# A change to a kernel

A Trainium2 kernel in raw Bass. Each change is traced through the code before it is run; then its result is given, and at the end why.

## The inputs

From the reference program:

~~~python
kernel_name = 'mk_adj_resnorm_d1_adj_r2_79a59b'
_drawn_inputs = setup_inputs
def setup_inputs(seed: int=0):
    np.random.seed(seed)
    _w = jnp.asarray
    def _rec_inputs():
        import jax
        import jax.numpy as jnp
        _gk = jax.random.key(seed)
        x = -0.0005963 + 1.001 * jax.random.normal(jax.random.fold_in(_gk, 1), (16, 512, 384), jnp.float32)
        _a = jax.random.bernoulli(jax.random.fold_in(_gk, 2), 0.03125, (16, 512, 512))
        _a = jnp.logical_or(_a, jnp.swapaxes(_a, -1, -2))
        _a = jnp.logical_or(_a, jnp.eye(512, dtype=bool))
        adj = _a
        return (x, adj)
    x, adj = _rec_inputs()
    def _L0_gnn_setup():
        import jax, jax.numpy as jnp
        import numpy as np
        ATT_HEAD = 12
        IN_DIM = 384
        OUT_DIM = IN_DIM // ATT_HEAD
        LEAKY_ALPHA = 0.2
        B, N = (8, 256)
        key = jax.random.key(seed)
        ks = jax.random.split(key, 8)
        feat_in = jax.random.normal(ks[0], (B, N, IN_DIM), dtype=jnp.float32)
        adj = jax.random.randint(ks[1], (B, N, N), 0, 2) > 0
        lim_W = float(np.sqrt(6.0 / (IN_DIM + OUT_DIM)))
        W = jax.random.uniform(ks[2], (ATT_HEAD, IN_DIM, OUT_DIM), minval=-lim_W, maxval=lim_W, dtype=jnp.float32)
        b = jnp.zeros((OUT_DIM,), dtype=jnp.float32)
        lim_w = float(np.sqrt(6.0 / (OUT_DIM + 1)))
        w_src = jax.random.uniform(ks[3], (ATT_HEAD, OUT_DIM, 1), minval=-lim_w, maxval=lim_w, dtype=jnp.float32)
        w_dst = jax.random.uniform(ks[4], (ATT_HEAD, OUT_DIM, 1), minval=-lim_w, maxval=lim_w, dtype=jnp.float32)
        std_H = float(np.sqrt(2.0 / (IN_DIM + IN_DIM)))
        H_w = jax.random.normal(ks[5], (IN_DIM, IN_DIM), dtype=jnp.float32) * std_H
        H_b = jax.random.normal(ks[6], (IN_DIM,), dtype=jnp.float32) * 0.01
        return {'feat_in': feat_in, 'adj': adj, 'W': W, 'b': b, 'w_src': w_src, 'w_dst': w_dst, 'H_w': H_w, 'H_b': H_b}
    _L0_gnn_all = _L0_gnn_setup()
    _L0_gnn_in = {k: v for k, v in _L0_gnn_all.items() if k in ('W', 'b', 'w_src', 'w_dst', 'H_w', 'H_b')}
    del _L0_gnn_all
    return {'x': x, 'adj': adj, 'L0_gnn_W': _L0_gnn_in['W'], 'L0_gnn_b': _L0_gnn_in['b'], 'L0_gnn_w_src': _L0_gnn_in['w_src'], 'L0_gnn_w_dst': _L0_gnn_in['w_dst'], 'L0_gnn_H_w': _L0_gnn_in['H_w'], 'L0_gnn_H_b': _L0_gnn_in['H_b']}
def setup_inputs(seed=0):
    import zlib
    import numpy as np
    out = dict(_drawn_inputs(seed))
    spreads = {'L0_gnn_b': (0.0, 0.1)}
    factors = {'L0_gnn_H_b': 35.675}
    for name, (base, spread) in spreads.items():
        noise = np.random.default_rng([zlib.crc32(name.encode()), seed]).standard_normal(out[name].shape)
        drawn = base * np.exp(spread * noise) if base else spread * noise
        out[name] = jnp.asarray(drawn.astype(out[name].dtype))
    for name, factor in factors.items():
        out[name] = (out[name] * factor).astype(out[name].dtype)
    return out
~~~

## The kernel

This version passes the check below. Parts that the changes do not touch are left out, as marked.

~~~python
import concourse.bass as bass
from concourse import mybir
from contextlib import ExitStack
F32 = mybir.dt.float32
F32R = mybir.dt.float32r
BF16 = mybir.dt.bfloat16
U8 = mybir.dt.uint8
ALU = mybir.AluOpType
ACT = mybir.ActivationFunctionType
AX = mybir.AxisListType
P = 128
ALPHA = 0.2
EPS = 1e-5
TINY = 1.2e-38
def gat_layernorm(nc, x, xT, adjT, W, HwT, w_cols, bias, H_b, out):
    B, N, D = x.shape
    E = bias.shape[0]
    H = D // E
    C = N // P
    KD = D // P
    HP = H // 2
    VW = 64
    SLOTS = 16
    SETUP = 18
    NPART = 3
    assert N == 512 and H * E == D and B % 2 == 0
    ctx = ExitStack()
    with ctx:
        def sb(name, shape, dt=F32):
            return ctx.enter_context(nc.sbuf_tensor(name, shape, dt))
        def pb(name):
            return ctx.enter_context(nc.psum_tensor(name, [P, 512], F32))
        def sem(name):
            return ctx.enter_context(nc.semaphore(name))
# ... lines 35 to 38 left out
        adj_in = sb("adj_in", [P, 2, C, N], U8)
        w_hi = sb("w_hi", [P, KD, 2 * D], F32R)
        w_lo = sb("w_lo", [P, KD, 2 * D], F32R)
        score_cols = sb("score_cols", [P, KD, 2])
        score_w = sb("score_w", [P, KD, 2, H])
        bias_row = sb("bias_row", [P, E])
        gate_bias_in = sb("gate_bias_in", [P, D])
        gate_bias = sb("gate_bias", [P, D], F32R)
        gate_bias_sel = sb("gate_bias_sel", [P, P], F32R)
        ident = sb("ident", [P, P])
# ... lines 49 to 56 left out
        h_sb = sb("h_sb", [P, C, D])
        hb_sum = sb("hb_sum", [P, 2, D])
        hb_tot = sb("hb_tot", [P, 2, D])
        th_T = sb("th_T", [P, KD, N])
        sd_ckh = sb("sd", [P, C * 2 * H])
        sd = sd_ckh[:].rearrange("p (c k h) -> p k c h", c=C, k=2)
        d_max_c = sb("d_max_c", [P, P])
# ... lines 64 to 73 left out
        gate_tanh = sb("gate_tanh", [P, C, D])
# ... lines 75 to 90 left out
        HG = [pb("hg0"), pb("hg1")]
        VB = [pb("vb0"), pb("vb1"), pb("vb2"), pb("vb3")]
        OUT = pb("out_T")
        TR = pb("tr0")
        sd_ps = HG[0][:, 0:2 * H * C]
        d_max_T = HG[0][:, P:2 * P]
        d_max = HG[0][:, 2 * P:2 * P + H]
        mean_ps = HG[0][:, 0:D]
        vtp = HG[0][:, 0:N // 2].bitcast(BF16)
        names = """st_last ld_w ld_wg ld_cols ld_rows ld_hb ld_xT ld_x ld_adj0 ld_adj1 st_y
            pool_setup dve_setup
            w_hi_done w_lo_done xhi_done xlo_done h_done hT_done th_done sd_done sd_copied hcopy_done g_done gate_done hb_done hb_sum_done hm_done
            scores mxT_done mxb_done exps_done vtp_done vT_done vals_done
            vb_ready ew_ready ew_free outT_copied tr_done inv_done att_done
            alone_done att1_done x_forms_done gate1_done elu_exp_done elu_done mixed moments rstd_done y_done last_mixed last_y_done""".split()
        S = {n: sem(n) for n in names}
        ld_adj = [S["ld_adj0"], S["ld_adj1"]]
        NSC = 9
        NMO = 2 * C + 2
        x_v = x.rearrange("b (c p) d -> b p c d", p=P)
        xT_v = xT.rearrange("b (k p) n -> b p k n", p=P)
        adj_v = adjT.rearrange("b (c p) n -> b p c n", p=P)
        out_v = out.rearrange("b (c p) d -> b p c d", p=P)
        block = ctx.enter_context(nc.Block())
        def program(eng, step, before=None, after=None):
            if before:
                before()
            step(0, 0, True, False)
            with eng.Fori(0, (B - 4) // 2) as i:
                step(2 * i + 1, 1, False, False)
                step(2 * i + 2, 0, False, False)
            step(B - 3, (B - 3) % 2, False, False)
            step(B - 2, (B - 2) % 2, False, False, False)
            step(B - 1, (B - 1) % 2, False, True, False)
            if after:
                after()
        @block.sync
        def _(sp):
            def before():
                sp.sem_inc(S["st_y"], 16)
                sp.dma_start(w_in[:, :, 0:D], W.rearrange("(k p) n -> p k n", p=P)).then_inc(S["ld_w"], 16)
                sp.dma_start(xT_in[:], xT_v[0]).then_inc(S["ld_xT"], 16)
                sp.dma_start(score_cols[:], w_cols).then_inc(S["ld_cols"], 16)
                sp.dma_start(bias_row[:], bias.rearrange("(o n) -> o n", o=1).broadcast_to([P, E])).then_inc(S["ld_rows"], 16)
                sp.dma_start(w_in[:, :, D:2 * D], HwT.rearrange("(k p) n -> p k n", p=P)).then_inc(S["ld_wg"], 16)
                sp.wait_ge(S["pool_setup"], 1)
                for r in (0, 32):
                    sp.dma_start(gate_bias_in[r:r + 1, :], H_b.rearrange("(o n) -> o n", o=1)).then_inc(S["ld_hb"], 16)
                sp.dma_start(adj_in[:, 0], adj_v[0]).then_inc(ld_adj[0], 16)
                load_xT(1)
# ... lines 141 to 144 left out
            def step(b, q, first, last, ahead=True):
                if not first and not last:
                    sp.wait_ge(S["alone_done"], b + 1)
                if ahead:
                    load_xT(b + 2)
                if not last:
                    sp.dma_start(adj_in[:, 1 - q], adj_v[b + 1]).then_inc(ld_adj[1 - q], 16)
                if not first:
                    sp.wait_ge(S["x_forms_done"], b)
                    sp.wait_ge(S["mixed"], 3 * b + 3)
                sp.dma_start(x_in[:], x_v[b]).then_inc(S["ld_x"], 16)
            def after():
                sp.wait_ge(S["last_y_done"], 2)
                sp.dma_start(out_v[B - 1][:, 2:C], y[:, 2:C]).then_inc(S["st_last"], 16)
                sp.wait_ge(S["st_y"], 16 * B + 16)
                sp.wait_ge(S["st_last"], 16)
            program(sp, step, before, after)
        @block.gpsimd
        def _(pool):
            g = nc.gpsimd
            def before():
# ... lines 166 to 179 left out
                for k in range(NPART):
                    g.affine_select(out=head_sel[:], in_=head_sel[:], compare_op=ALU.not_equal, fill=1.0,
                                    base=-H * k, pattern=[[-1, H], [0, P]],
                                    channel_multiplier=1).then_inc(S["pool_setup"], 1)
                    pool.wait_ge(S["pool_setup"], 12 + k)
                pool.wait_ge(S["ld_cols"], 16)
                g.tensor_scalar(score_w[:], score_cols[:].unsqueeze(3).broadcast_to([P, KD, 2, H]), 1.0, 0.0,
                                ALU.mult, ALU.add).then_inc(S["pool_setup"], 1)
                pool.wait_ge(S["pool_setup"], 15)
                g.affine_select(out=score_w[:], in_=score_w[:], compare_op=ALU.is_ge, fill=0.0, base=0,
                                pattern=[[P, KD], [0, 2], [-E, H]], channel_multiplier=1).then_inc(S["pool_setup"], 1)
                pool.wait_ge(S["pool_setup"], 16)
                g.affine_select(out=score_w[:], in_=score_w[:], compare_op=ALU.is_ge, fill=0.0, base=E - 1,
                                pattern=[[-P, KD], [0, 2], [E, H]], channel_multiplier=-1).then_inc(S["pool_setup"], 1)
                pool.wait_ge(S["ld_rows"], 16)
                g.tensor_scalar(bias_row[:], bias_row[:], 1.0, 1.0, ALU.mult, ALU.add).then_inc(S["pool_setup"], 1)
                pool.wait_ge(S["pool_setup"], SETUP)
                add_bias(0, 0)
                values(0, 0)
                for c in range(C):
                    split_low(1, 1, c)
            def split_low(b, q, c):
                n = slice(c * P, (c + 1) * P)
                pool.wait_ge(S["xhi_done"], C * b + c + 1)
                g.tensor_tensor(xT_lo[:, q, :, n], xT_in[:, :, n], xT_hi[:, q, :, n].bitcast(F32),
                                ALU.subtract).then_inc(S["xlo_done"], 1)
            def add_bias(b, q):
                pool.wait_ge(S["hT_done"], KD * b + KD)
                g.tensor_tensor(h_sb[:].rearrange("p c (h e) -> p (c h) e", e=E), h_sb[:].rearrange("p c (h e) -> p (c h) e", e=E),
                                bias_row[:].unsqueeze(1).broadcast_to([P, C * H, E]), ALU.add).then_inc(S["hb_done"], 1)
                pool.wait_ge(S["hb_done"], b + 1)
                g.tensor_tensor(hb_sum[:], h_sb[:, 0:2], h_sb[:, 2:4], ALU.add).then_inc(S["hb_sum_done"], 1)
                pool.wait_ge(S["hb_sum_done"], 2 * b + 1)
                if not isinstance(b, int) or b > 1:
                    pool.wait_ge(S["hm_done"], b - 1)
                g.tensor_tensor(hb_tot[:, q], hb_sum[:, 0], hb_sum[:, 1], ALU.add).then_inc(S["hb_sum_done"], 1)
            def values(b, q):
                pool.wait_ge(S["exps_done"], 3 * b + 1)
                for c in range(C):
                    o = vals[:, q, c]
                    g.tensor_tensor(o[:, :, 0:E], h_sb[:, c].rearrange("p (h e) -> p h e", e=E),
                                    o[:, :, E:E + 1].broadcast_to([P, H, E]), ALU.mult).then_inc(S["vals_done"], 1)
# ... lines 222 to 225 left out
            def mix(b):
                pool.wait_ge(S["gate1_done"], b + 1)
                pool.wait_ge(S["mixed"], 3 * b + 4)
                g.tensor_tensor(ex[:], gate[:], ex[:], ALU.mult).then_inc(S["mixed"], 1)
                pool.wait_ge(S["mixed"], 3 * b + 5)
                pool.wait_ge(S["st_y"], 16 * b + 16)
                g.tensor_tensor(y[:], x_in[:], ex[:], ALU.add).then_inc(S["mixed"], 1)
            def scale(b):
                pool.wait_ge(S["moments"], NMO * b + NMO)
                g.tensor_tensor(rstd[:], var[:], half[:], ALU.pow).then_inc(S["rstd_done"], 1)
                pool.wait_ge(S["rstd_done"], 2 * b + 1)
                g.tensor_tensor(shift[:], neg_mean[:], rstd[:], ALU.mult).then_inc(S["rstd_done"], 1)
            def step(b, q, first, last, ahead=True):
                if not first:
                    subtract_x(b - 1)
                if not last:
                    add_bias(b + 1, 1 - q)
                if not first:
                    mix(b - 1)
                if not last:
                    values(b + 1, 1 - q)
                if not first:
                    scale(b - 1)
                if ahead:
                    for c in range(C):
                        split_low(b + 2, q, c)
            def after():
                scale(B - 1)
            program(pool, step, before, after)
        @block.scalar
        def _(act):
            a = nc.scalar
            def before():
# ... lines 259 to 262 left out
                act.wait_ge(S["ld_wg"], 16)
                a.activation(w_hi[:, :, D:2 * D], w_in[:, :, D:2 * D], ACT.Copy).then_inc(S["w_hi_done"], 1)
                for c in range(C):
                    features(0, c)
                for k in range(KD):
                    tanh_T(0, k)
                copy_sd(0)
                for c in range(C):
                    split(1, 1, c)
                act.wait_ge(S["dve_setup"], 10)
                exps(0, 0)
                copy_vT(0, 0)
                gates(0, 0)
            def split(b, q, c):
                n = slice(c * P, (c + 1) * P)
                act.wait_ge(S["ld_xT"], 16 * b + 16)
                if not isinstance(b, int) or b > 1:
                    act.wait_ge(S["g_done"], C * (b - 2) + c + 1)
                a.activation(xT_hi[:, q, :, n], xT_in[:, :, n], ACT.Copy).then_inc(S["xhi_done"], 1)
            def features(b, c):
                act.wait_ge(S["h_done"], C * b + c + 1)
                act.wait_ge(S["vals_done"], C * b)
                a.activation(h_sb[:, c], HG[(c + 1) % 2][:, 0:D], ACT.Copy).then_inc(S["hcopy_done"], 1)
            def tanh_T(b, k):
                act.wait_ge(S["hT_done"], KD * b + k + 1)
                act.wait_ge(S["sd_done"], b)
                a.activation(th_T[:, k], HG[(k + 1) % 2][:], ACT.Tanh).then_inc(S["th_done"], 1)
            def copy_sd(b):
                act.wait_ge(S["sd_done"], b + 1)
                act.wait_ge(S["scores"], NSC * b)
                a.activation(sd_ckh[:], sd_ps, ACT.Copy).then_inc(S["sd_copied"], 1)
            def gates(b, c):
                act.wait_ge(S["g_done"], C * b + c + 1)
                act.wait_ge(S["gate1_done"], b)
                a.activation(gate_tanh[:, c], HG[1][:, 0:D], ACT.Tanh, scale=0.5).then_inc(S["gate_done"], 1)
            def exps(b, q):
                act.wait_ge(S["scores"], NSC * b + 3)
                a.activation(vals[:, q, :, :, E], d_rel[:], ACT.Exp, scale=ALPHA).then_inc(S["exps_done"], 1)
                a.activation(u[:, q], d_rel[:], ACT.Exp, scale=1 - ALPHA).then_inc(S["exps_done"], 1)
                act.wait_ge(S["scores"], NSC * b + 5)
                a.activation(v[:], s_exp[:], ACT.Exp).then_inc(S["exps_done"], 1)
            def copy_vT(b, q):
                act.wait_ge(S["vtp_done"], b + 1)
                a.activation(v_T[:, q], vtp, ACT.Copy).then_inc(S["vT_done"], 1)
            def copy_out(b, j):
                act.wait_ge(S["ew_free"], SLOTS + 4 * H * b + 8 * j + 8)
                if j > 1 or not isinstance(b, int) or b:
                    act.wait_ge(S["tr_done"], HP * b + j - 1)
                a.activation(att_T[:, j % 2], OUT[:], ACT.Identity, bias=tiny[:, 0:1]).then_inc(S["outT_copied"], 1)
            def x_forms(b):
                act.wait_ge(S["ld_x"], 16 * b + 16)
                act.wait_ge(S["mixed"], 3 * b + 3)
                a.activation(x_plus1[:], x_in[:], ACT.Identity, bias=plus1[:, 0:1]).then_inc(S["x_forms_done"], 1)
            def gate_quarter(b):
                act.wait_ge(S["gate_done"], C * b + C)
                act.wait_ge(S["mixed"], 3 * b + 2)
                a.activation(gate[:], gate_tanh[:], ACT.Identity, bias=quarter[:, 0:1], scale=0.25).then_inc(S["gate1_done"], 1)
# ... lines 320 to 322 left out
            def normalise(b):
                act.wait_ge(S["rstd_done"], 2 * b + 2)
                for c in range(C):
                    a.activation(y[:, c], y[:, c], ACT.Identity, bias=shift[:, c:c + 1],
                                 scale=rstd[:, c:c + 1]).then_inc(S["y_done"], 1)
                act.wait_ge(S["y_done"], C * b + C)
                act.dma_start(out_v[b], y[:]).then_inc(S["st_y"], 16)
            def step(b, q, first, last, ahead=True):
                if not first:
                    gates(b, 0)
                copy_out(b, 0)
                if not first:
                    elu_exp(b - 1, 1 - q)
                if not last:
                    for c in range(3):
                        features(b + 1, c)
                copy_out(b, 1)
                if not last:
                    features(b + 1, 3)
                    for k in range(KD):
                        tanh_T(b + 1, k)
                copy_out(b, 2)
                if not last:
                    copy_sd(b + 1)
                gates(b, 1)
                copy_out(b, 3)
                if not last:
                    exps(b + 1, 1 - q)
                gates(b, 2)
                if ahead:
                    for c in range(3):
                        split(b + 2, q, c)
                copy_out(b, 4)
                gates(b, 3)
                if ahead:
                    split(b + 2, q, 3)
                if not last:
                    copy_vT(b + 1, 1 - q)
                copy_out(b, 5)
                gate_quarter(b)
                x_forms(b)
                if not first:
                    normalise(b - 1)
            def after():
                act.wait_ge(S["att1_done"], C * B)
                for c in range(C):
                    a.activation(ex[:, c], att[:, (B - 1) % 2, c], ACT.Exp, bias=minus1[:, 0:1]).then_inc(S["elu_exp_done"], 1)
                act.wait_ge(S["rstd_done"], 2 * B)
                for c in range(2):
                    a.activation(y[:, c], y[:, c], ACT.Identity, bias=shift[:, c:c + 1],
                                 scale=rstd[:, c:c + 1]).then_inc(S["y_done"], 1)
                act.wait_ge(S["y_done"], C * (B - 1) + 2)
                act.dma_start(out_v[B - 1][:, 0:2], y[:, 0:2]).then_inc(S["st_y"], 16)
            program(act, step, before, after)
        @block.vector
        def _(dve):
            ve = nc.vector
            def before():
# ... lines 381 to 407 left out
                ve.tensor_tensor(gate_bias[32:33, :], gate_bias_in[32:33, :], gate_bias[32:33, :].bitcast(F32),
                                 ALU.subtract).then_inc(S["dve_setup"], 1)
                dve.wait_ge(S["dve_setup"], 12)
                scores_max(0)
                scores_all_max(0)
                for f in scores_rel(0) + split_v(0):
                    f()
            def sc(b, k):
                dve.wait_ge(S["scores"], NSC * b + k)
            def scores_max(b):
                dve.wait_ge(S["sd_copied"], b + 1)
                ve.tensor_reduce(d_max_c[:, 0:H], sd[:, 1].rearrange("p c h -> p h c"), AX.X, ALU.max).then_inc(S["scores"], 1)
            def scores_all_max(b):
                dve.wait_ge(S["mxT_done"], b + 1)
                ve.tensor_reduce(d_max_r[0:H, :], d_max_T[0:H, :], AX.X, ALU.max).then_inc(S["scores"], 1)
            def scores_rel(b):
                m = d_max.unsqueeze(1).broadcast_to([P, C, H])
                def relative():
                    dve.wait_ge(S["mxb_done"], b + 1)
                    ve.tensor_tensor(d_rel[:], sd[:, 1], m, ALU.subtract).then_inc(S["scores"], 1)
                    ve.tensor_tensor(s_rel[:], sd[:, 0], m, ALU.add).then_inc(S["scores"], 1)
                def exponent():
                    sc(b, 4)
                    ve.tensor_scalar(s_exp[:], s_rel[:], ALPHA - 1, 0.0, ALU.mult, ALU.min).then_inc(S["scores"], 1)
                return [relative, exponent]
# ... lines 433 to 436 left out
                    ve.tensor_copy(v_parts[:, :, 0:H], v[:]).then_inc(S["scores"], 1)
                def rest():
                    sc(b, 6)
                    ve.tensor_tensor(v_rest[:], v[:], v_parts[:, :, 0:H], ALU.subtract).then_inc(S["scores"], 1)
                def middle():
                    sc(b, 7)
                    ve.tensor_copy(v_parts[:, :, H:2 * H], v_rest[:]).then_inc(S["scores"], 1)
# ... lines 444 to 466 left out
                        ve.tensor_scalar(alone[:], t[:, :, 0, E], TINY, None, ALU.is_le).then_inc(S["alone_done"], 1)
# ... lines 468 to 497 left out
            def step(b, q, first, last, ahead=True):
                dve.wait_ge(ld_adj[q], 8 * (b - q) + 16)
                dve.wait_ge(S["exps_done"], 3 * b + 3)
                for j in range(HP):
                    between = {}
                    if j == 1 and not first:
                        between[4] = [lambda: elu(b - 1, 1 - q)]
                    if j == 3 and not last:
                        between[7] = [lambda: scores_max(b + 1)]
                    if j == 4 and not last:
                        between[2] = [lambda: scores_all_max(b + 1)]
                        between |= {i: [f] for i, f in zip((5, 6), scores_rel(b + 1))}
                        between[8] = split_v(b + 1)[:1]
                    if j == 5 and not last:
                        between |= {i + 1: [f] for i, f in enumerate(split_v(b + 1)[1:])}
                    if j == 5 and not first:
                        between[4] = [lambda: aggregate(b - 1)]
                    if j:
# ... lines 516 to 552 left out
        def _(pe):
            te = nc.tensor
            def before():
                te.sem_inc(S["ew_free"], SLOTS)
                pe.wait_ge(S["w_lo_done"], 1)
                for c in range(C):
                    features(0, 0, c)
                pe.wait_ge(S["pool_setup"], SETUP)
                for k in range(KD):
                    transpose_h(0, k)
                score_sums(0)
                max_T(0)
                max_all(0)
                pe.wait_ge(S["w_lo_done"], 2)
                pe.wait_ge(S["dve_setup"], 12)
                gates(0, 0, 0, False)
                transpose_v(0)
                broadcast_v(0, 0, 0)
                broadcast_v(0, 0, 1)
# ... lines 572 to 583 left out
            def features(b, q, c):
                pe.wait_ge(S["xhi_done"], C * b + c + 1)
                pe.wait_ge(S["xlo_done"], C * b + c + 1)
                if isinstance(b, int) and b == 0:
                    if c > 1:
                        pe.wait_ge(S["hcopy_done"], c - 1)
                elif c == 0:
                    pe.wait_ge(S["gate_done"], C * (b - 1) + 1)
                elif c == 1:
                    pe.wait_ge(S["vT_done"], b)
                    if not isinstance(b, int) or b > 1:
                        pe.wait_ge(S["att1_done"], C * (b - 1))
                else:
                    pe.wait_ge(S["hcopy_done"], C * b + c - 1)
                products(HG[(c + 1) % 2], q, c, 0, []).then_inc(S["h_done"], 1)
            def transpose_h(b, k):
                if k == 0:
                    pe.wait_ge(S["hcopy_done"], C * b + C)
                elif k == 2:
                    pe.wait_ge(S["th_done"], KD * b + 1)
                for c in range(C):
                    last = te.transpose(HG[(k + 1) % 2][:, c * P:(c + 1) * P], h_sb[:, c, k * P:(k + 1) * P], ident[:])
                last.then_inc(S["hT_done"], 1)
            def score_sums(b):
                pe.wait_ge(S["th_done"], KD * b + KD)
                for c in range(C):
                    for k in range(KD):
                        last = te.matmul(sd_ps[:, 2 * H * c:2 * H * (c + 1)], th_T[:, k, c * P:(c + 1) * P],
                                         score_w[:, k].rearrange("p s h -> p (s h)"), start=(k == 0), stop=(k == KD - 1))
                last.then_inc(S["sd_done"], 1)
            def max_T(b):
                pe.wait_ge(S["sd_copied"], b + 1)
                pe.wait_ge(S["scores"], NSC * b + 1)
                te.transpose(d_max_T, d_max_c[:], ident[:]).then_inc(S["mxT_done"], 1)
            def max_all(b):
                pe.wait_ge(S["scores"], NSC * b + 2)
                te.matmul(d_max, d_max_r[:, 0:1].broadcast_to([P, P]), ident[:, 0:H],
                          start=True, stop=True).then_inc(S["mxb_done"], 1)
            def gates(b, q, c, tanh_before):
                pe.wait_ge(S["gate_done"], C * b + c)
                if tanh_before:
                    pe.wait_ge(S["th_done"], KD * (b + 1) + KD)
                products(HG[1], q, c, D, [(gate_bias_sel[:], gate_bias[:])]).then_inc(S["g_done"], 1)
            def means(b, q):
                pe.wait_ge(S["hb_sum_done"], 2 * b + 2)
                te.matmul(mean_ps, mean_w[:], hb_tot[:, q], start=True, stop=True).then_inc(S["hm_done"], 1)
            def transpose_v(b):
                pe.wait_ge(S["scores"], NSC * b + NSC)
                for c in range(C):
                    last = te.transpose(vtp[:, c * P:(c + 1) * P], v_parts[:, c], ident_bf[:])
                last.then_inc(S["vtp_done"], 1)
            def broadcast_v(b, q, h):
                if h == 0:
                    pe.wait_ge(S["vT_done"], b + 1)
                if h > 3 or not isinstance(b, int) or b:
                    pe.wait_ge(S["ew_ready"], 4 * H * b + 2 * C * (h // 2 - 2) + 2 * C - 1 + h % 2)
                te.matmul(VB[h % 4][:], head_sel[:, h], v_T[:, q], start=True, stop=True).then_inc(S["vb_ready"], 1)
# ... lines 641 to 654 left out
            def transpose_out(b, j):
                pe.wait_ge(S["outT_copied"], HP * b + j + 1)
                if j > 0 or not isinstance(b, int) or b:
                    pe.wait_ge(S["att_done"], HP * b + j)
                for c in range(C):
                    last = te.transpose(TR[:, c * P:(c + 1) * P], att_T[:, j % 2, c * P:(c + 1) * P], ident[:])
                last.then_inc(S["tr_done"], 1)
            def step(b, q, first, last, ahead=True):
                broadcast_v(b, q, 2)
                if not first:
                    gates(b, q, 0, False)
                    transpose_out(b - 1, HP - 1)
                broadcast_v(b, q, 3)
                if not first:
                    pe.wait_ge(S["vT_done"], b + 1)
                    means(b - 1, 1 - q)
                attend(b, q, 0, last)
                broadcast_v(b, q, 4)
                if not last:
                    features(b + 1, 1 - q, 0)
                transpose_out(b, 0)
                broadcast_v(b, q, 5)
                if not last:
                    features(b + 1, 1 - q, 1)
                    features(b + 1, 1 - q, 2)
                attend(b, q, 1, last)
                broadcast_v(b, q, 6)
                if not last:
                    features(b + 1, 1 - q, 3)
                transpose_out(b, 1)
                broadcast_v(b, q, 7)
                if not last:
                    for k in range(KD):
                        transpose_h(b + 1, k)
                attend(b, q, 2, last)
                broadcast_v(b, q, 8)
                if not last:
                    score_sums(b + 1)
                transpose_out(b, 2)
                broadcast_v(b, q, 9)
                gates(b, q, 1, not last)
                if not last:
                    max_T(b + 1)
                attend(b, q, 3, last)
                broadcast_v(b, q, 10)
                if not last:
                    max_all(b + 1)
                gates(b, q, 2, False)
                transpose_out(b, 3)
                broadcast_v(b, q, 11)
                attend(b, q, 4, last)
                gates(b, q, 3, False)
                transpose_out(b, 4)
                if not last:
                    transpose_v(b + 1)
                attend(b, q, 5, last)
            def after():
                transpose_out(B - 1, HP - 1)
                means(B - 1, (B - 1) % 2)
            program(pe, step, before, after)
def kernel(x, adj, L0_gnn_W, L0_gnn_b, L0_gnn_w_src, L0_gnn_w_dst, L0_gnn_H_w, L0_gnn_H_b):
# ... lines 716 to 718 left out
    x, adj, W = np.asarray(x), np.asarray(adj), np.asarray(L0_gnn_W)
    H, D, E = W.shape
    arrays = {
        "x": x,
        "xT": x.transpose(0, 2, 1),
        "adjT": adj.transpose(0, 2, 1),
        "W": W.transpose(1, 0, 2).reshape(D, H * E),
        "HwT": np.asarray(L0_gnn_H_w).T,
        "w_cols": np.stack([np.asarray(L0_gnn_w_src), np.asarray(L0_gnn_w_dst)]).reshape(2, D // P, P).transpose(2, 1, 0),
        "bias": np.asarray(L0_gnn_b),
        "H_b": np.asarray(L0_gnn_H_b),
    }
    arrays = {f"in_{k}": np.ascontiguousarray(a) for k, a in arrays.items()}
    nc = bacc.Bacc("TRN2", target_bir_lowering=False, num_devices=1)
    args = [nc.dram_tensor(k, a.shape, mybir.dt.from_np(a.dtype), kind="ExternalInput").ap() for k, a in arrays.items()]
    out = nc.dram_tensor("out", x.shape, mybir.dt.from_np(x.dtype), kind="ExternalOutput").ap()
# ... lines 735 to 738 left out
~~~

## The check

Each version is built for the chip and then run in the instruction-level simulator with its race detector on. The run must end, and the outputs must be finite and agree with the reference within bounds. A version can fail by a data race, a semaphore race, a deadlock, NaN or inf, wrong values, a read of memory that it has not written, or a refusal by the build. The simulator fills memory that was never written with NaN and refuses most reads of bytes that still belong to an earlier tile.

## Change 1, to the kernel above

~~~diff
--- before.py
+++ after.py
@@ -12,7 +12,7 @@
 ALPHA = 0.2
 EPS = 1e-5
 TINY = 1.2e-38
-def gat_layernorm(nc, x, xT, adjT, W, HwT, w_cols, bias, H_b, out):
+def gat_layernorm(nc, x, xT, adjT, W, HwT, w_rows, bias, H_b, out):
     B, N, D = x.shape
     E = bias.shape[0]
     H = D // E
@@ -21,7 +21,7 @@
     HP = H // 2
     VW = 64
     SLOTS = 16
-    SETUP = 18
+    SETUP = 15
     NPART = 3
     assert N == 512 and H * E == D and B % 2 == 0
     ctx = ExitStack()
@@ -39,8 +39,7 @@
         adj_in = sb("adj_in", [P, 2, C, N], U8)
         w_hi = sb("w_hi", [P, KD, 2 * D], F32R)
         w_lo = sb("w_lo", [P, KD, 2 * D], F32R)
-        score_cols = sb("score_cols", [P, KD, 2])
-        score_w = sb("score_w", [P, KD, 2, H])
+        score_w = sb("score_w", [P, 2, D])
         bias_row = sb("bias_row", [P, E])
         gate_bias_in = sb("gate_bias_in", [P, D])
         gate_bias = sb("gate_bias", [P, D], F32R)
@@ -57,7 +56,8 @@
         h_sb = sb("h_sb", [P, C, D])
         hb_sum = sb("hb_sum", [P, 2, D])
         hb_tot = sb("hb_tot", [P, 2, D])
-        th_T = sb("th_T", [P, KD, N])
+        th = sb("th", [P, C, D])
+        th_w = sb("th_w", [P, 2, 2, D])
         sd_ckh = sb("sd", [P, C * 2 * H])
         sd = sd_ckh[:].rearrange("p (c k h) -> p k c h", c=C, k=2)
         d_max_c = sb("d_max_c", [P, P])
@@ -92,14 +92,14 @@
         VB = [pb("vb0"), pb("vb1"), pb("vb2"), pb("vb3")]
         OUT = pb("out_T")
         TR = pb("tr0")
-        sd_ps = HG[0][:, 0:2 * H * C]
+        G_BANK = [HG[1], HG[0], HG[1], HG[1]]
         d_max_T = HG[0][:, P:2 * P]
         d_max = HG[0][:, 2 * P:2 * P + H]
         mean_ps = HG[0][:, 0:D]
         vtp = HG[0][:, 0:N // 2].bitcast(BF16)
         names = """st_last ld_w ld_wg ld_cols ld_rows ld_hb ld_xT ld_x ld_adj0 ld_adj1 st_y
             pool_setup dve_setup
-            w_hi_done w_lo_done xhi_done xlo_done h_done hT_done th_done sd_done sd_copied hcopy_done g_done gate_done hb_done hb_sum_done hm_done
+            w_hi_done w_lo_done xhi_done xlo_done h_done th_done thw_done sd_done hcopy_done g_done gate_done hb_done hb_sum_done hm_done
             scores mxT_done mxb_done exps_done vtp_done vT_done vals_done
             vb_ready ew_ready ew_free outT_copied tr_done inv_done att_done
             alone_done att1_done x_forms_done gate1_done elu_exp_done elu_done mixed moments rstd_done y_done last_mixed last_y_done""".split()
@@ -116,10 +116,10 @@
             if before:
                 before()
             step(0, 0, True, False)
+            step(1, 1, False, False)
             with eng.Fori(0, (B - 4) // 2) as i:
-                step(2 * i + 1, 1, False, False)
                 step(2 * i + 2, 0, False, False)
-            step(B - 3, (B - 3) % 2, False, False)
+                step(2 * i + 3, 1, False, False)
             step(B - 2, (B - 2) % 2, False, False, False)
             step(B - 1, (B - 1) % 2, False, True, False)
             if after:
@@ -130,7 +130,7 @@
                 sp.sem_inc(S["st_y"], 16)
                 sp.dma_start(w_in[:, :, 0:D], W.rearrange("(k p) n -> p k n", p=P)).then_inc(S["ld_w"], 16)
                 sp.dma_start(xT_in[:], xT_v[0]).then_inc(S["ld_xT"], 16)
-                sp.dma_start(score_cols[:], w_cols).then_inc(S["ld_cols"], 16)
+                sp.dma_start(score_w[:], w_rows.rearrange("(o s) n -> o s n", o=1).broadcast_to([P, 2, D])).then_inc(S["ld_cols"], 16)
                 sp.dma_start(bias_row[:], bias.rearrange("(o n) -> o n", o=1).broadcast_to([P, E])).then_inc(S["ld_rows"], 16)
                 sp.dma_start(w_in[:, :, D:2 * D], HwT.rearrange("(k p) n -> p k n", p=P)).then_inc(S["ld_wg"], 16)
                 sp.wait_ge(S["pool_setup"], 1)
@@ -182,29 +182,29 @@
                                     base=-H * k, pattern=[[-1, H], [0, P]],
                                     channel_multiplier=1).then_inc(S["pool_setup"], 1)
                     pool.wait_ge(S["pool_setup"], 12 + k)
-                pool.wait_ge(S["ld_cols"], 16)
-                g.tensor_scalar(score_w[:], score_cols[:].unsqueeze(3).broadcast_to([P, KD, 2, H]), 1.0, 0.0,
-                                ALU.mult, ALU.add).then_inc(S["pool_setup"], 1)
-                pool.wait_ge(S["pool_setup"], 15)
-                g.affine_select(out=score_w[:], in_=score_w[:], compare_op=ALU.is_ge, fill=0.0, base=0,
-                                pattern=[[P, KD], [0, 2], [-E, H]], channel_multiplier=1).then_inc(S["pool_setup"], 1)
-                pool.wait_ge(S["pool_setup"], 16)
-                g.affine_select(out=score_w[:], in_=score_w[:], compare_op=ALU.is_ge, fill=0.0, base=E - 1,
-                                pattern=[[-P, KD], [0, 2], [E, H]], channel_multiplier=-1).then_inc(S["pool_setup"], 1)
                 pool.wait_ge(S["ld_rows"], 16)
                 g.tensor_scalar(bias_row[:], bias_row[:], 1.0, 1.0, ALU.mult, ALU.add).then_inc(S["pool_setup"], 1)
                 pool.wait_ge(S["pool_setup"], SETUP)
+                pool.wait_ge(S["ld_cols"], 16)
+                for c in range(C):
+                    weigh(0, c)
                 add_bias(0, 0)
                 values(0, 0)
                 for c in range(C):
                     split_low(1, 1, c)
+            def weigh(b, c):
+                pool.wait_ge(S["th_done"], C * b + c + 1)
+                if c > 1 or not isinstance(b, int) or b:
+                    pool.wait_ge(S["sd_done"], C * b + c - 1)
+                g.tensor_tensor(th_w[:, c % 2], th[:, c].unsqueeze(1).broadcast_to([P, 2, D]), score_w[:],
+                                ALU.mult).then_inc(S["thw_done"], 1)
             def split_low(b, q, c):
                 n = slice(c * P, (c + 1) * P)
                 pool.wait_ge(S["xhi_done"], C * b + c + 1)
                 g.tensor_tensor(xT_lo[:, q, :, n], xT_in[:, :, n], xT_hi[:, q, :, n].bitcast(F32),
                                 ALU.subtract).then_inc(S["xlo_done"], 1)
             def add_bias(b, q):
-                pool.wait_ge(S["hT_done"], KD * b + KD)
+                pool.wait_ge(S["hcopy_done"], C * b + C)
                 g.tensor_tensor(h_sb[:].rearrange("p c (h e) -> p (c h) e", e=E), h_sb[:].rearrange("p c (h e) -> p (c h) e", e=E),
                                 bias_row[:].unsqueeze(1).broadcast_to([P, C * H, E]), ALU.add).then_inc(S["hb_done"], 1)
                 pool.wait_ge(S["hb_done"], b + 1)
@@ -236,19 +236,20 @@
                 pool.wait_ge(S["rstd_done"], 2 * b + 1)
                 g.tensor_tensor(shift[:], neg_mean[:], rstd[:], ALU.mult).then_inc(S["rstd_done"], 1)
             def step(b, q, first, last, ahead=True):
+                if not last:
+                    for c in range(C):
+                        weigh(b + 1, c)
                 if not first:
                     subtract_x(b - 1)
+                    mix(b - 1)
                 if not last:
                     add_bias(b + 1, 1 - q)
-                if not first:
-                    mix(b - 1)
-                if not last:
                     values(b + 1, 1 - q)
-                if not first:
-                    scale(b - 1)
                 if ahead:
                     for c in range(C):
                         split_low(b + 2, q, c)
+                if not first:
+                    scale(b - 1)
             def after():
                 scale(B - 1)
             program(pool, step, before, after)
@@ -264,15 +265,11 @@
                 a.activation(w_hi[:, :, D:2 * D], w_in[:, :, D:2 * D], ACT.Copy).then_inc(S["w_hi_done"], 1)
                 for c in range(C):
                     features(0, c)
-                for k in range(KD):
-                    tanh_T(0, k)
-                copy_sd(0)
                 for c in range(C):
                     split(1, 1, c)
                 act.wait_ge(S["dve_setup"], 10)
                 exps(0, 0)
                 copy_vT(0, 0)
-                gates(0, 0)
             def split(b, q, c):
                 n = slice(c * P, (c + 1) * P)
                 act.wait_ge(S["ld_xT"], 16 * b + 16)
@@ -283,18 +280,13 @@
                 act.wait_ge(S["h_done"], C * b + c + 1)
                 act.wait_ge(S["vals_done"], C * b)
                 a.activation(h_sb[:, c], HG[(c + 1) % 2][:, 0:D], ACT.Copy).then_inc(S["hcopy_done"], 1)
-            def tanh_T(b, k):
-                act.wait_ge(S["hT_done"], KD * b + k + 1)
-                act.wait_ge(S["sd_done"], b)
-                a.activation(th_T[:, k], HG[(k + 1) % 2][:], ACT.Tanh).then_inc(S["th_done"], 1)
-            def copy_sd(b):
-                act.wait_ge(S["sd_done"], b + 1)
-                act.wait_ge(S["scores"], NSC * b)
-                a.activation(sd_ckh[:], sd_ps, ACT.Copy).then_inc(S["sd_copied"], 1)
+                if not isinstance(b, int) or b:
+                    act.wait_ge(S["thw_done"], C * (b - 1) + c + 1)
+                a.activation(th[:, c], HG[(c + 1) % 2][:, 0:D], ACT.Tanh).then_inc(S["th_done"], 1)
             def gates(b, c):
                 act.wait_ge(S["g_done"], C * b + c + 1)
                 act.wait_ge(S["gate1_done"], b)
-                a.activation(gate_tanh[:, c], HG[1][:, 0:D], ACT.Tanh, scale=0.5).then_inc(S["gate_done"], 1)
+                a.activation(gate_tanh[:, c], G_BANK[c][:, 0:D], ACT.Tanh, scale=0.5).then_inc(S["gate_done"], 1)
             def exps(b, q):
                 act.wait_ge(S["scores"], NSC * b + 3)
                 a.activation(vals[:, q, :, :, E], d_rel[:], ACT.Exp, scale=ALPHA).then_inc(S["exps_done"], 1)
@@ -329,41 +321,41 @@
                 act.dma_start(out_v[b], y[:]).then_inc(S["st_y"], 16)
             def step(b, q, first, last, ahead=True):
                 if not first:
-                    gates(b, 0)
+                    x_forms(b - 1)
+                if not last:
+                    features(b + 1, 0)
+                if not isinstance(b, int) or b > 1:
+                    normalise(b - 2)
+                if not last:
+                    features(b + 1, 1)
                 copy_out(b, 0)
                 if not first:
                     elu_exp(b - 1, 1 - q)
                 if not last:
-                    for c in range(3):
-                        features(b + 1, c)
+                    features(b + 1, 2)
+                    features(b + 1, 3)
+                if not first:
+                    gate_quarter(b - 1)
                 copy_out(b, 1)
-                if not last:
-                    features(b + 1, 3)
-                    for k in range(KD):
-                        tanh_T(b + 1, k)
+                gates(b, 0)
+                gates(b, 1)
                 copy_out(b, 2)
-                if not last:
-                    copy_sd(b + 1)
-                gates(b, 1)
+                gates(b, 2)
                 copy_out(b, 3)
                 if not last:
                     exps(b + 1, 1 - q)
-                gates(b, 2)
-                if ahead:
-                    for c in range(3):
-                        split(b + 2, q, c)
-                copy_out(b, 4)
                 gates(b, 3)
                 if ahead:
-                    split(b + 2, q, 3)
+                    for c in range(C):
+                        split(b + 2, q, c)
                 if not last:
                     copy_vT(b + 1, 1 - q)
+                copy_out(b, 4)
                 copy_out(b, 5)
-                gate_quarter(b)
-                x_forms(b)
-                if not first:
-                    normalise(b - 1)
             def after():
+                gate_quarter(B - 1)
+                x_forms(B - 1)
+                normalise(B - 2)
                 act.wait_ge(S["att1_done"], C * B)
                 for c in range(C):
                     a.activation(ex[:, c], att[:, (B - 1) % 2, c], ACT.Exp, bias=minus1[:, 0:1]).then_inc(S["elu_exp_done"], 1)
@@ -408,14 +400,20 @@
                 ve.tensor_tensor(gate_bias[32:33, :], gate_bias_in[32:33, :], gate_bias[32:33, :].bitcast(F32),
                                  ALU.subtract).then_inc(S["dve_setup"], 1)
                 dve.wait_ge(S["dve_setup"], 12)
+                for c in range(C):
+                    head_sums(0, c)
                 scores_max(0)
                 scores_all_max(0)
                 for f in scores_rel(0) + split_v(0):
                     f()
             def sc(b, k):
                 dve.wait_ge(S["scores"], NSC * b + k)
+            def head_sums(b, c):
+                dve.wait_ge(S["thw_done"], C * b + c + 1)
+                ve.tensor_reduce(sd_ckh[:, 2 * H * c:2 * H * (c + 1)], th_w[:, c % 2].rearrange("p s (h e) -> p (s h) e", e=E),
+                                 AX.X, ALU.add).then_inc(S["sd_done"], 1)
             def scores_max(b):
-                dve.wait_ge(S["sd_copied"], b + 1)
+                dve.wait_ge(S["sd_done"], C * b + C)
                 ve.tensor_reduce(d_max_c[:, 0:H], sd[:, 1].rearrange("p c h -> p h c"), AX.X, ALU.max).then_inc(S["scores"], 1)
             def scores_all_max(b):
                 dve.wait_ge(S["mxT_done"], b + 1)
@@ -500,16 +498,20 @@
                 dve.wait_ge(S["exps_done"], 3 * b + 3)
                 for j in range(HP):
                     between = {}
+                    if j == 1 and not last:
+                        between[2] = [lambda: head_sums(b + 1, 0)]
+                        between[8] = [lambda: head_sums(b + 1, 1)]
                     if j == 1 and not first:
                         between[4] = [lambda: elu(b - 1, 1 - q)]
+                    if j == 2 and not last:
+                        between[3] = [lambda: head_sums(b + 1, 2)]
+                        between[7] = [lambda: head_sums(b + 1, 3)]
+                        between[8] = [lambda: scores_max(b + 1)]
                     if j == 3 and not last:
-                        between[7] = [lambda: scores_max(b + 1)]
+                        between[4] = [lambda: scores_all_max(b + 1)]
+                        between |= {i: [f] for i, f in zip((7, 8), scores_rel(b + 1))}
                     if j == 4 and not last:
-                        between[2] = [lambda: scores_all_max(b + 1)]
-                        between |= {i: [f] for i, f in zip((5, 6), scores_rel(b + 1))}
-                        between[8] = split_v(b + 1)[:1]
-                    if j == 5 and not last:
-                        between |= {i + 1: [f] for i, f in enumerate(split_v(b + 1)[1:])}
+                        between |= {i: [f] for i, f in zip((2, 3, 4, 8), split_v(b + 1))}
                     if j == 5 and not first:
                         between[4] = [lambda: aggregate(b - 1)]
                     if j:
@@ -558,14 +560,10 @@
                 for c in range(C):
                     features(0, 0, c)
                 pe.wait_ge(S["pool_setup"], SETUP)
-                for k in range(KD):
-                    transpose_h(0, k)
-                score_sums(0)
                 max_T(0)
                 max_all(0)
                 pe.wait_ge(S["w_lo_done"], 2)
                 pe.wait_ge(S["dve_setup"], 12)
-                gates(0, 0, 0, False)
                 transpose_v(0)
                 broadcast_v(0, 0, 0)
                 broadcast_v(0, 0, 1)
@@ -586,44 +584,32 @@
                 pe.wait_ge(S["xlo_done"], C * b + c + 1)
                 if isinstance(b, int) and b == 0:
                     if c > 1:
-                        pe.wait_ge(S["hcopy_done"], c - 1)
+                        pe.wait_ge(S["th_done"], c - 1)
                 elif c == 0:
-                    pe.wait_ge(S["gate_done"], C * (b - 1) + 1)
-                elif c == 1:
+                    pe.wait_ge(S["gate_done"], C * (b - 1))
+                elif c == 3:
                     pe.wait_ge(S["vT_done"], b)
-                    if not isinstance(b, int) or b > 1:
-                        pe.wait_ge(S["att1_done"], C * (b - 1))
+                    pe.wait_ge(S["att1_done"], C * (b - 1))
                 else:
-                    pe.wait_ge(S["hcopy_done"], C * b + c - 1)
+                    pe.wait_ge(S["th_done"], C * b + c)
                 products(HG[(c + 1) % 2], q, c, 0, []).then_inc(S["h_done"], 1)
-            def transpose_h(b, k):
-                if k == 0:
-                    pe.wait_ge(S["hcopy_done"], C * b + C)
-                elif k == 2:
-                    pe.wait_ge(S["th_done"], KD * b + 1)
-                for c in range(C):
-                    last = te.transpose(HG[(k + 1) % 2][:, c * P:(c + 1) * P], h_sb[:, c, k * P:(k + 1) * P], ident[:])
-                last.then_inc(S["hT_done"], 1)
-            def score_sums(b):
-                pe.wait_ge(S["th_done"], KD * b + KD)
-                for c in range(C):
-                    for k in range(KD):
-                        last = te.matmul(sd_ps[:, 2 * H * c:2 * H * (c + 1)], th_T[:, k, c * P:(c + 1) * P],
-                                         score_w[:, k].rearrange("p s h -> p (s h)"), start=(k == 0), stop=(k == KD - 1))
-                last.then_inc(S["sd_done"], 1)
             def max_T(b):
-                pe.wait_ge(S["sd_copied"], b + 1)
                 pe.wait_ge(S["scores"], NSC * b + 1)
+                if not isinstance(b, int) or b:
+                    pe.wait_ge(S["gate_done"], C * (b - 1) + 2)
                 te.transpose(d_max_T, d_max_c[:], ident[:]).then_inc(S["mxT_done"], 1)
             def max_all(b):
                 pe.wait_ge(S["scores"], NSC * b + 2)
                 te.matmul(d_max, d_max_r[:, 0:1].broadcast_to([P, P]), ident[:, 0:H],
                           start=True, stop=True).then_inc(S["mxb_done"], 1)
-            def gates(b, q, c, tanh_before):
-                pe.wait_ge(S["gate_done"], C * b + c)
-                if tanh_before:
-                    pe.wait_ge(S["th_done"], KD * (b + 1) + KD)
-                products(HG[1], q, c, D, [(gate_bias_sel[:], gate_bias[:])]).then_inc(S["g_done"], 1)
+            def gates(b, q, c, last):
+                if c > 1:
+                    pe.wait_ge(S["gate_done"], C * b + c - (1 if c == 2 else 0))
+                elif not last:
+                    pe.wait_ge(S["th_done"], C * (b + 1) + 3 + c)
+                elif c == 1:
+                    pe.wait_ge(S["att1_done"], C * b)
+                products(G_BANK[c], q, c, D, [(gate_bias_sel[:], gate_bias[:])]).then_inc(S["g_done"], 1)
             def means(b, q):
                 pe.wait_ge(S["hb_sum_done"], 2 * b + 2)
                 te.matmul(mean_ps, mean_w[:], hb_tot[:, q], start=True, stop=True).then_inc(S["hm_done"], 1)
@@ -661,52 +647,48 @@
                 last.then_inc(S["tr_done"], 1)
             def step(b, q, first, last, ahead=True):
                 broadcast_v(b, q, 2)
+                if not last:
+                    features(b + 1, 1 - q, 0)
                 if not first:
-                    gates(b, q, 0, False)
                     transpose_out(b - 1, HP - 1)
                 broadcast_v(b, q, 3)
                 if not first:
                     pe.wait_ge(S["vT_done"], b + 1)
                     means(b - 1, 1 - q)
+                if not last:
+                    features(b + 1, 1 - q, 1)
                 attend(b, q, 0, last)
                 broadcast_v(b, q, 4)
                 if not last:
-                    features(b + 1, 1 - q, 0)
+                    features(b + 1, 1 - q, 2)
                 transpose_out(b, 0)
                 broadcast_v(b, q, 5)
                 if not last:
-                    features(b + 1, 1 - q, 1)
-                    features(b + 1, 1 - q, 2)
+                    features(b + 1, 1 - q, 3)
                 attend(b, q, 1, last)
                 broadcast_v(b, q, 6)
-                if not last:
-                    features(b + 1, 1 - q, 3)
+                gates(b, q, 0, last)
                 transpose_out(b, 1)
                 broadcast_v(b, q, 7)
-                if not last:
-                    for k in range(KD):
-                        transpose_h(b + 1, k)
+                gates(b, q, 1, last)
                 attend(b, q, 2, last)
                 broadcast_v(b, q, 8)
                 if not last:
-                    score_sums(b + 1)
+                    max_T(b + 1)
+                gates(b, q, 2, last)
+                if not last:
+                    max_all(b + 1)
                 transpose_out(b, 2)
                 broadcast_v(b, q, 9)
-                gates(b, q, 1, not last)
-                if not last:
-                    max_T(b + 1)
                 attend(b, q, 3, last)
                 broadcast_v(b, q, 10)
-                if not last:
-                    max_all(b + 1)
-                gates(b, q, 2, False)
+                gates(b, q, 3, last)
                 transpose_out(b, 3)
                 broadcast_v(b, q, 11)
                 attend(b, q, 4, last)
-                gates(b, q, 3, False)
+                if not last:
+                    transpose_v(b + 1)
                 transpose_out(b, 4)
-                if not last:
-                    transpose_v(b + 1)
                 attend(b, q, 5, last)
             def after():
                 transpose_out(B - 1, HP - 1)
@@ -724,7 +706,7 @@
         "adjT": adj.transpose(0, 2, 1),
         "W": W.transpose(1, 0, 2).reshape(D, H * E),
         "HwT": np.asarray(L0_gnn_H_w).T,
-        "w_cols": np.stack([np.asarray(L0_gnn_w_src), np.asarray(L0_gnn_w_dst)]).reshape(2, D // P, P).transpose(2, 1, 0),
+        "w_rows": np.stack([np.asarray(L0_gnn_w_src), np.asarray(L0_gnn_w_dst)]).reshape(2, D),
         "bias": np.asarray(L0_gnn_b),
         "H_b": np.asarray(L0_gnn_H_b),
     }
~~~

### Trace

1. Hunks in order.
- Signature, `SETUP`: `w_cols` becomes `w_rows`, `pool_setup` total 18 to 15.
- Buffers: `score_w` becomes [P,2,D]; `score_cols` and `th_T` go; `th`, `th_w` arrive.
- PSUM: `sd_ps` goes; `G_BANK = [HG[1], HG[0], HG[1], HG[1]]`. Semaphores `hT_done`, `sd_copied` go, `thw_done` arrives.
- `program`: step 1 peeled, loop starts at 2.
- SP: broadcast DMA into `score_w`.
- Pool: `weigh` added; `add_bias` waits on `hcopy_done`; step reordered, `mix` before `add_bias`, `scale` last.
- ACT: `features` also writes `th`; `gates` reads `G_BANK`; `x_forms`, `gate_quarter`, `normalise` move one step later.
- DVE: `head_sums` writes `sd_ckh`; `between` slots move.
- PE: transposes of h and the score sums go; new waits in `features`, `max_T`, `gates`; step reordered.
- Host: `w_rows` is (2, D).

2. `SETUP` count. Three Pool increments go (one `tensor_scalar`, two `affine_select`): 18 - 3 = 15. After the last head_sel increment the wait is 12 + 2 = 14, and the bias row makes 15. This agrees.

3. Loop peel, B = 16. Steps 0 and 1, then i = 0..5 gives 2..13, then 14 and 15. Parities 0,1,0,1 match q. `normalise(b - 2)` runs at 2..15 for batches 0..13, and `after` does 14 and the first half of 15. `y_done` before the last half is 4*15 = 60, and the wait is 60 + 2. Consistent.

4. `score_w`. It is DMA-written under `ld_cols`, and Pool waits `ld_cols` 16 before the first `weigh`. Shape [P,2,D] against `th[:, c].unsqueeze(1)` broadcast to [P,2,D]: legal, all SBUF. (2,D) flattened per head matches "p s (h e)". Growth in SBUF is 3072 - 312 + 6144 = 8904 bytes per partition; the total cannot be formed from the lines printed.

5. `th` and `th_w` reuse. ACT `features(b,c)` waits `thw_done` 4(b-1)+c+1, so the earlier `weigh(b-1,c)` has read `th[:, c]`. `weigh(b,c)` waits `sd_done` 4b+c-1, which is `head_sums` two pieces back, the last reader of `th_w[:, c % 2]`. For b = 0, c = 2: `sd_done` 1. For b = 1, c = 0: `sd_done` 3, the piece (0,2). Both are right.

6. Does an in-place `add_bias` meet a reader of `h_sb`? The transposes that read it are gone, tanh now reads PSUM, and `hcopy_done` 4b+4 covers the four copies. Closed by that wait.

7. Moved ACT work. SP in step b waits `x_forms_done` b and `mixed` 3b+3, which is `mix(b-1)` finished; ACT makes `x_forms(b-1)` at the head of its step b. `mix(b-1)` needs `st_y` 16b: 16 at start plus stores of batches 0..b-2, and `normalise(b-2)` stands early in ACT's step b. `gates(b,0)` needs `gate1_done` b, from `gate_quarter(b-1)` earlier in the same step. No cycle appears here.

8. HG[1] on PE. `features(b+1,0)` waits `gate_done` 4b, so `gates(b-1,3)` has been read. `features(b+1,2)` waits `th_done` 4(b+1)+2, beyond the read of piece 0. `gates(b,0)` waits `th_done` 4(b+1)+3, the read of piece 2. `gates(b,2)` waits 4b+1 and `gates(b,3)` waits 4b+3. In the last step `gates(15,0)` has no wait of its own, but `pe.wait_ge(S["vT_done"], b + 1)` earlier in that step is met by `copy_vT(15)`, which ACT issues after `gates(14,3)`; the Trainium skill's PSUM page gives ScalarE a strict FIFO queue. HG[1] closes.

9. HG[0] on PE. Its users are `features` pieces 1 and 3 (`HG[(c + 1) % 2]` gives 0 for c = 1 and c = 3), `means`, `gates` piece 1, `max_T`, `max_all` and `transpose_v`. The order in PE step b is:
- `pe.wait_ge(S["vT_done"], b + 1)`, then `means(b - 1, 1 - q)`;
- directly after, `features(b + 1, 1 - q, 1)`.
`means` writes `mean_ps = HG[0][:, 0:D]`. The features product writes `HG[0]`, with D output columns as its reader `HG[(c + 1) % 2][:, 0:D]` shows. Must the next write wait for the reader of `mean_ps`?

10. Waits of `features(b+1,1)`. With its own b as b+1 and c = 1: the first branch is for batch 0, `c == 0` and `c == 3` do not match, so the `else` applies: `th_done` 4(b+1)+1. Before it come `xhi_done` and `xlo_done`. The old `c == 1` branch held `vT_done` and `att1_done` 4(b-1); both now stand under `c == 3`.

11. Could `th_done` 4(b+1)+1 imply that the means have been consumed? It is incremented by ACT's tanh of `features(b+1,0)`, whose product PE issued before `means`. ACT's step b before that tanh holds `x_forms(b-1)`, with waits `ld_x` 16b and `mixed` 3b, and the waits `h_done`, `vals_done` and `thw_done`. None depends on `hm_done` b. So the wait can be met before `means(b-1)` has even started.

12. Could the split halves `xhi_done`, `xlo_done` of batch b+1 imply it? They come from ACT and Pool work of step b-1, also before `means(b-1)`. `products` takes the bank, q, c, a column offset and extra pairs, no batch number, so it has no batch value to form such a wait from. Nothing stands between the two PE calls.

13. Who reads the means? `add_means` is left out, so its lines are not known. However, a PSUM result must be read by ScalarE or VectorE after the matmul completes, signalled by `hm_done`. Whichever reader it is, its read comes after `means(b-1)` and nothing makes PE's very next products wait for it. The direct consumption signal PE has is `att1_done` 4b: waited at `features(b+1,3)`, and, in the last step, at `gates(15,1)` through `elif c == 1`. That last-step wait shows the same bank being protected correctly there.

14. First trip by numbers. Step 0 has no `means`. In step 1, `means(0,0)` writes HG[0], then `features(2,0,1)` waits `th_done` 9, `xhi_done` 10 and `xlo_done` 10, then writes HG[0]. The wait for `att1_done` 4 comes only at `features(2,0,3)`, after the overwrite. A middle trip b = 6 is the same: `th_done` 29 against a needed `att1_done` 24. The last step, 15, has no features and is safe.

15. What follows in the machine? The reader is released by `hm_done` while PE goes on to write the same bank and partitions. The PSUM page of the Trainium skill says that a TensorE write and another engine's read of one bank and quadrant collide, and that the hardware does not arbitrate. Values would also be lost: the mean columns become feature columns.

16. Remaining places. `max_T(b+1)` waits `gate_done` 4b+2, the read of `gates(b,1)` in HG[0]. `gates(b,1)` waits `th_done` 4(b+1)+4, the read of piece 3. `transpose_v` waits all nine `scores`, past the readers of `d_max`. Piece 3 after piece 1 is covered by piece 2's wait 4(b+1)+2 on the same queue. DVE's `head_sums` at j = 1 and 2 need features issued before `attend(b,q,1)` and ACT copies that need only early `ew_free`; no cycle shows in the printed lines.

17. Weighing. One fault stands out: from step 1 on, `features(b+1,1)` overwrites `mean_ps` with no order against its reader, on every schedule. Wrong values would be its consequence, but unordered accesses to the same PSUM bank are met first. The forecast is a data race on HG[0].

Verdict before the run: it fails with a data race (chance of passing: 4 in 100).

### Result

The version failed with a data race.

~~~text
PsumBankConflict: PSUM bank conflict (core 0): DVE READ(hg0) and the earlier PE WRITE(hg0) both use PSUM bank 0, partitions 0-31, and nothing orders them: the earlier instruction is PE instruction #231 and engine DVE is only synchronized with PE instructions through #222.
Prior Instruction I-3102 :  PE Matmult out=[dt.float32@hg0_set:[[512, 128], [1, 384]]] in=[dt.float32r@w_hi_set+1536:[[2304, 128], [1, 384]], dt.float32r@xT_lo_set+1152:[[3072, 128], [1, 128]]] start_tensor_calc=False stop_tensor_calc=True tile_size=(128, 128) tile_position=(0, 0)  update:S[h_done]++1
Current Instruction I-1449 : DVE TensorScalarPtr wait:S[alone_done]>=1 out=[dt.float32@att_set:[[3072, 128], [1, 384]]] in=[dt.float32@hg0_set:[[512, 128], [1, 384]], dt.float32@alone_set:[[4, 128], [1, 1]], dt.float32@att_set:[[3072, 128], [1, 384]]] op0=AluOpType.mult reverse0=False op1=AluOpType.add reverse1=False apply_transpose=False is_tensor_scalar_addr=False is_scalar_tensor_tensor=True is_tensor_tensor_scan=False negate_second_output=False  update:S[att1_done]++1
~~~

## Trying a fix

Steps 9 to 14 found it. In the message, PE #231, the `features` product with `h_done`, writes `hg0`; the DVE `att1_done` instruction reads the means there, ordered only through PE #222. Moving `att1_done` to `c == 3` caused it; piece 1 needs that wait because it first overwrites `mean_ps`.

~~~diff
--- before.py
+++ after.py
@@ -590,7 +590,8 @@
                 elif c == 3:
                     pe.wait_ge(S["vT_done"], b)
-                    pe.wait_ge(S["att1_done"], C * (b - 1))
                 else:
                     pe.wait_ge(S["th_done"], C * b + c)
+                    if c == 1:
+                        pe.wait_ge(S["att1_done"], C * (b - 1))
                 products(HG[(c + 1) % 2], q, c, 0, []).then_inc(S["h_done"], 1)
             def max_T(b):
~~~

In step b, piece 1 of batch b+1 now waits for `att1_done` 4b, all four reads of `means(b - 1)`. Pieces 2 and 3 follow on the PE queue. The new risk is a deadlock, since the wait stands before `attend(b, q, 0, last)`. The reads likely come before `elu` at j = 1 and need only `transpose_out(b - 1, HP - 1)`, the means and early broadcasts, all issued earlier. A hidden second race is the other risk; passing is likely. Chance of passing: 83 in 100.

The patched version passed the check.

The pass confirms the missing wait and that no deadlock arises in the simulator; the patched version was not run on a chip. The forecast's place for the reads, before `elu` at j = 1, was a guess at left-out lines, and the pass does not show it. The patch cures the fault.

## Why change 1 failed

The deciding rule comes from the PSUM page of the Trainium skill: nothing arbitrates a TensorE write against another engine's access to one bank and quadrant, so software must order them. In the passing kernel, the wait for `att1_done` under `c == 1` protected the bank from batch 2 on. A chip could be harmed too, by a collision or overwritten means (not run).

The trace in hindsight. The forecast before the run was right. Steps 9 to 14 decided it, and the pass of the patched version bears them out. Step 16 is false in "ACT copies that need only early `ew_free`": `features` also waits for `h_done`, `vals_done` and, after batch 0, `thw_done`, and `normalise(b - 2)` before piece 1 waits for `rstd_done`. The verdict did not use it. Step 13 names `add_means` as the reader, a name that no printed line shows, and step 12 took `products`, whose body is left out, to hold no wait for that reader. The result settles the reader as a DVE instruction.

To carry over. When a change reorders the producers that share a PSUM bank, list each bank's writes in issue order and check that each write that starts new content is ordered after all readers of the content before it, by its own wait or by an earlier one on the same queue. A wait for some other piece is enough only if it implies those reads. A wait moved from one branch index to another should be checked against the write it used to guard.
